# Order of the vector engine's expert-output scaling against its routing work for groups 2 and 3 in the expert stage

A Trainium2 kernel in raw Bass, reviewed for correctness before it was run.

## The reference

~~~python
import numpy as np
import jax
import jax.numpy as jnp
def _softmax(x, axis=-1):
    return jax.nn.softmax(x, axis=axis)
def _gelu(x):
    return jax.nn.gelu(x, approximate=True)
def _silu(x):
    return jax.nn.silu(x)
def _sigmoid(x):
    return jax.nn.sigmoid(x)
def _layernorm(x, axis=-1, eps=1e-05):
    m = jnp.mean(x, axis=axis, keepdims=True)
    v = jnp.var(x, axis=axis, keepdims=True)
    return (x - m) / jnp.sqrt(v + eps)
def _scatter_add(tgt, idx, src, axis=0):
    return tgt.at[idx].add(src)
def _segment_sum(src, seg, n):
    return jax.ops.segment_sum(src, seg, n)
kernel_name = 'mk_sandwich_d2_jaxref_r8_a190e8'
def setup_inputs(seed: int=0):
    np.random.seed(seed)
    _w = jnp.asarray
    def _L0_attn_setup():
        import jax, jax.numpy as jnp
        import numpy as np
        NUM_HEADS = 1
        LN_EPS = 1e-05
        key = jax.random.key(seed)
        ks = jax.random.split(key, 4)
        B, L, D = (8, 512, 128)
        x = jax.random.normal(ks[0], (B, L, D), dtype=jnp.float32)
        qkv_w = jax.random.normal(ks[1], (3 * D, D), dtype=jnp.float32) * np.float32(np.sqrt(1.0 / D))
        qkv_b = jnp.zeros((3 * D,), dtype=jnp.float32)
        proj_w = jax.random.normal(ks[2], (D, D), dtype=jnp.float32) * np.float32(np.sqrt(1.0 / D))
        proj_b = jnp.zeros((D,), dtype=jnp.float32)
        return {'x': x, 'norm_w': jnp.ones((D,), dtype=jnp.float32), 'norm_b': jnp.zeros((D,), dtype=jnp.float32), 'qkv_w': qkv_w, 'qkv_b': qkv_b, 'proj_w': proj_w, 'proj_b': proj_b}
    _L0_attn_in = _L0_attn_setup()
    def _L0_ffn_setup():
        import jax, jax.numpy as jnp
        import numpy as np
        EPS = 1e-08
        def _ternary_linear(x, w):
            alpha = jnp.mean(jnp.abs(w))
            w_t = jnp.sign(w) * (jnp.abs(w) > 0.5 * alpha).astype(w.dtype)
            w_q = w + jax.lax.stop_gradient(w_t - w)
            d = x.shape[-1]
            rms = jnp.sqrt(jnp.sum(x * x, axis=-1, keepdims=True)) / jnp.sqrt(jnp.asarray(d, x.dtype))
            x_norm = x / (rms + EPS)
            return jnp.einsum('bsd,fd->bsf', x_norm, w_q)
        key = jax.random.key(seed)
        k1, k2, k3 = jax.random.split(key, 3)
        d_model, d_ff = (128, 512)
        B, S = (4, 512)
        x = jax.random.normal(k1, (B, S, d_model), dtype=jnp.float32)
        w_up = jax.random.normal(k2, (d_ff, d_model), dtype=jnp.float32) * 0.02
        w_down = jax.random.normal(k3, (d_model, d_ff), dtype=jnp.float32) * 0.02
        return {'x': x, 'w_up': w_up, 'w_down': w_down}
    _L0_ffn_in = _L0_ffn_setup()
    def _L1_attn_setup():
        import jax, jax.numpy as jnp
        import numpy as np
        HIDDEN = 128
        HEADS = 16
        HEAD_DIM = HIDDEN // HEADS
        ROPE_BASE = 10000.0
        def _rope_cos_sin(seq_len, dim):
            inv_freq = 1.0 / ROPE_BASE ** (jnp.arange(0, dim, 2, dtype=jnp.float32) / dim)
            t = jnp.arange(seq_len, dtype=jnp.float32)
            freqs = jnp.einsum('i,j->ij', t, inv_freq)
            emb = jnp.concatenate([freqs, freqs], axis=-1)
            return (jnp.cos(emb), jnp.sin(emb))
        def _apply_rope(x, cos, sin):
            x1, x2 = (x[..., 0::2], x[..., 1::2])
            c = cos[..., :x1.shape[-1]]
            s = sin[..., :x1.shape[-1]]
            return jnp.concatenate([x1 * c - x2 * s, x1 * s + x2 * c], axis=-1)
        key = jax.random.key(seed)
        ks = jax.random.split(key, 9)
        B, S = (4, 256)
        lim = 1.0 / np.sqrt(HIDDEN)
        def lin(kw, kb):
            W = jax.random.uniform(kw, (HIDDEN, HIDDEN), jnp.float32, -lim, lim)
            b = jax.random.uniform(kb, (HIDDEN,), jnp.float32, -lim, lim)
            return (W, b)
        Wq, bq = lin(ks[0], ks[1])
        Wk, bk = lin(ks[2], ks[3])
        Wv, bv = lin(ks[4], ks[5])
        Wo, bo = lin(ks[6], ks[7])
        x = jax.random.normal(ks[8], (B, S, HIDDEN), jnp.float32)
        return {'x': x, 'Wq': Wq, 'bq': bq, 'Wk': Wk, 'bk': bk, 'Wv': Wv, 'bv': bv, 'Wo': Wo, 'bo': bo}
    _L1_attn_in = _L1_attn_setup()
    def _L1_ffn_setup():
        import math
        import jax, jax.numpy as jnp
        import numpy as np
        E = 24
        def layer_norm(x, w, b, eps=1e-06):
            m = x.mean(-1, keepdims=True)
            v = x.var(-1, keepdims=True)
            return (x - m) / jnp.sqrt(v + eps) * w + b
        def top2_dispatch(x, Wg, C):
            logits = x @ Wg
            gates = jax.nn.softmax(logits, axis=-1)
            idx1 = jnp.argmax(gates, axis=-1)
            m1 = jax.nn.one_hot(idx1, E, dtype=x.dtype)
            masked = jnp.where(m1 > 0, -jnp.inf, logits)
            idx2 = jnp.argmax(masked, axis=-1)
            m2 = jax.nn.one_hot(idx2, E, dtype=x.dtype)
            loc1 = jnp.cumsum(m1, axis=0) - m1
            loc2 = jnp.cumsum(m2, axis=0) - m2 + jnp.sum(m1, axis=0, keepdims=True)
            m1 = m1 * (loc1 < C)
            m2 = m2 * (loc2 < C)
            g1 = jnp.sum(gates * m1, axis=-1)
            g2 = jnp.sum(gates * m2, axis=-1)
            denom = jnp.maximum(g1 + g2, 1e-09)
            g1, g2 = (g1 / denom, g2 / denom)
            p1 = jnp.sum(loc1 * m1, axis=-1).astype(jnp.int32)
            p2 = jnp.sum(loc2 * m2, axis=-1).astype(jnp.int32)
            c1 = g1[:, None, None] * m1[:, :, None] * jax.nn.one_hot(p1, C, dtype=x.dtype)[:, None, :]
            c2 = g2[:, None, None] * m2[:, :, None] * jax.nn.one_hot(p2, C, dtype=x.dtype)[:, None, :]
            combine = c1 + c2
            dispatch = (combine > 0).astype(x.dtype)
            return (combine, dispatch)
        def moe_apply(x, combine, dispatch, W, b):
            disp = jnp.einsum('sec,sd->ecd', dispatch, x)
            h = jnp.einsum('ecd,edf->ecf', disp, W) + b[:, None, :]
            return jnp.einsum('sec,ecf->sf', combine, h)
        b, seq, d_in, d_hid = (4, 256, 128, 512)
        ks = jax.random.split(jax.random.key(seed), 6)
        s = 0.02
        return {'x': jax.random.normal(ks[0], (b, seq, d_in), dtype=jnp.float32), 'Wg': jax.random.normal(ks[1], (d_in, E), dtype=jnp.float32) * s, 'W1': jax.random.normal(ks[2], (E, d_in, d_hid), dtype=jnp.float32) * s, 'b1': jnp.zeros((E, d_hid), dtype=jnp.float32), 'W2': jax.random.normal(ks[3], (E, d_hid, d_in), dtype=jnp.float32) * s, 'b2': jnp.zeros((E, d_in), dtype=jnp.float32), 'ln_hid_w': jnp.ones((4, d_hid), dtype=jnp.float32), 'ln_hid_b': jnp.zeros((4, d_hid), dtype=jnp.float32), 'ln_out_w': jnp.ones((d_in,), dtype=jnp.float32), 'ln_out_b': jnp.zeros((d_in,), dtype=jnp.float32)}
    _L1_ffn_in = _L1_ffn_setup()
    _d = {'L0_attn_x': _L0_attn_in['x'], 'L0_attn_norm_w': _L0_attn_in['norm_w'], 'L0_attn_norm_b': _L0_attn_in['norm_b'], 'L0_attn_qkv_w': _L0_attn_in['qkv_w'], 'L0_attn_qkv_b': _L0_attn_in['qkv_b'], 'L0_attn_proj_w': _L0_attn_in['proj_w'], 'L0_attn_proj_b': _L0_attn_in['proj_b'], 'L0_ffn_w_up': _L0_ffn_in['w_up'], 'L0_ffn_w_down': _L0_ffn_in['w_down'], 'L1_attn_Wq': _L1_attn_in['Wq'], 'L1_attn_bq': _L1_attn_in['bq'], 'L1_attn_Wk': _L1_attn_in['Wk'], 'L1_attn_bk': _L1_attn_in['bk'], 'L1_attn_Wv': _L1_attn_in['Wv'], 'L1_attn_bv': _L1_attn_in['bv'], 'L1_attn_Wo': _L1_attn_in['Wo'], 'L1_attn_bo': _L1_attn_in['bo'], 'L1_ffn_Wg': _L1_ffn_in['Wg'], 'L1_ffn_W1': _L1_ffn_in['W1'], 'L1_ffn_b1': _L1_ffn_in['b1'], 'L1_ffn_W2': _L1_ffn_in['W2'], 'L1_ffn_b2': _L1_ffn_in['b2'], 'L1_ffn_ln_hid_w': _L1_ffn_in['ln_hid_w'], 'L1_ffn_ln_hid_b': _L1_ffn_in['ln_hid_b'], 'L1_ffn_ln_out_w': _L1_ffn_in['ln_out_w'], 'L1_ffn_ln_out_b': _L1_ffn_in['ln_out_b']}
    _x0 = _d['L0_attn_x']
    _d['L0_attn_x'] = jax.random.normal(jax.random.fold_in(jax.random.key(seed), 1), (4, 1024, 128), dtype=_x0.dtype)
    del _x0
    return _d
def reference(L0_attn_x, L0_attn_norm_w, L0_attn_norm_b, L0_attn_qkv_w, L0_attn_qkv_b, L0_attn_proj_w, L0_attn_proj_b, L0_ffn_w_up, L0_ffn_w_down, L1_attn_Wq, L1_attn_bq, L1_attn_Wk, L1_attn_bk, L1_attn_Wv, L1_attn_bv, L1_attn_Wo, L1_attn_bo, L1_ffn_Wg, L1_ffn_W1, L1_ffn_b1, L1_ffn_W2, L1_ffn_b2, L1_ffn_ln_hid_w, L1_ffn_ln_hid_b, L1_ffn_ln_out_w, L1_ffn_ln_out_b):
    def _L0_attn_ref(x, norm_w, norm_b, qkv_w, qkv_b, proj_w, proj_b):
        import jax, jax.numpy as jnp
        import numpy as np
        NUM_HEADS = 1
        LN_EPS = 1e-05
        B, L, D = x.shape
        H = NUM_HEADS
        mu = jnp.mean(x, axis=-1, keepdims=True)
        var = jnp.mean(jnp.square(x - mu), axis=-1, keepdims=True)
        h = (x - mu) / jnp.sqrt(var + LN_EPS) * norm_w + norm_b
        qkv = h @ qkv_w.T + qkv_b
        qkv = qkv.reshape(B * H, L // H, 3, D)
        q, k, v = (qkv[..., 0, :], qkv[..., 1, :], qkv[..., 2, :])
        scale = np.float32(1.0 / np.sqrt(L // H))
        w = jax.nn.softmax(jnp.einsum('ncq,nck->nqk', q, k * scale), axis=2)
        a = jnp.einsum('nqk,nck->ncq', w, v)
        a = a.reshape(B, L, D)
        return a @ proj_w.T + proj_b + x
    def _L0_ffn_ref(x, w_up, w_down):
        import jax, jax.numpy as jnp
        import numpy as np
        EPS = 1e-08
        def _ternary_linear(x, w):
            alpha = jnp.mean(jnp.abs(w))
            w_t = jnp.sign(w) * (jnp.abs(w) > 0.5 * alpha).astype(w.dtype)
            w_q = w + jax.lax.stop_gradient(w_t - w)
            d = x.shape[-1]
            rms = jnp.sqrt(jnp.sum(x * x, axis=-1, keepdims=True)) / jnp.sqrt(jnp.asarray(d, x.dtype))
            x_norm = x / (rms + EPS)
            return jnp.einsum('bsd,fd->bsf', x_norm, w_q)
        h = jax.nn.gelu(_ternary_linear(x, w_up), approximate=False)
        return _ternary_linear(h, w_down)
    def _L1_attn_ref(x, Wq, bq, Wk, bk, Wv, bv, Wo, bo):
        import jax, jax.numpy as jnp
        import numpy as np
        HIDDEN = 128
        HEADS = 16
        HEAD_DIM = HIDDEN // HEADS
        ROPE_BASE = 10000.0
        def _rope_cos_sin(seq_len, dim):
            inv_freq = 1.0 / ROPE_BASE ** (jnp.arange(0, dim, 2, dtype=jnp.float32) / dim)
            t = jnp.arange(seq_len, dtype=jnp.float32)
            freqs = jnp.einsum('i,j->ij', t, inv_freq)
            emb = jnp.concatenate([freqs, freqs], axis=-1)
            return (jnp.cos(emb), jnp.sin(emb))
        def _apply_rope(x, cos, sin):
            x1, x2 = (x[..., 0::2], x[..., 1::2])
            c = cos[..., :x1.shape[-1]]
            s = sin[..., :x1.shape[-1]]
            return jnp.concatenate([x1 * c - x2 * s, x1 * s + x2 * c], axis=-1)
        B, S, _ = x.shape
        scale = HEAD_DIM ** (-0.5)
        def proj(W, b):
            y = jnp.einsum('bsd,ed->bse', x, W) + b
            return y.reshape(B, S, HEADS, HEAD_DIM).transpose(0, 2, 1, 3)
        q = proj(Wq, bq)
        k = proj(Wk, bk)
        v = proj(Wv, bv)
        cos, sin = _rope_cos_sin(S, HEAD_DIM)
        cos = cos[None, None]
        sin = sin[None, None]
        q = _apply_rope(q, cos, sin) * scale
        k = _apply_rope(k, cos, sin)
        attn = jnp.einsum('bhsd,bhtd->bhst', q, k)
        attn = jax.nn.softmax(attn, axis=-1)
        out = jnp.einsum('bhst,bhtd->bhsd', attn, v)
        out = out.transpose(0, 2, 1, 3).reshape(B, S, HIDDEN)
        return jnp.einsum('bsd,ed->bse', out, Wo) + bo
    def _L1_ffn_ref(x, Wg, W1, b1, W2, b2, ln_hid_w, ln_hid_b, ln_out_w, ln_out_b):
        import math
        import jax, jax.numpy as jnp
        import numpy as np
        E = 24
        def layer_norm(x, w, b, eps=1e-06):
            m = x.mean(-1, keepdims=True)
            v = x.var(-1, keepdims=True)
            return (x - m) / jnp.sqrt(v + eps) * w + b
        def top2_dispatch(x, Wg, C):
            logits = x @ Wg
            gates = jax.nn.softmax(logits, axis=-1)
            idx1 = jnp.argmax(gates, axis=-1)
            m1 = jax.nn.one_hot(idx1, E, dtype=x.dtype)
            masked = jnp.where(m1 > 0, -jnp.inf, logits)
            idx2 = jnp.argmax(masked, axis=-1)
            m2 = jax.nn.one_hot(idx2, E, dtype=x.dtype)
            loc1 = jnp.cumsum(m1, axis=0) - m1
            loc2 = jnp.cumsum(m2, axis=0) - m2 + jnp.sum(m1, axis=0, keepdims=True)
            m1 = m1 * (loc1 < C)
            m2 = m2 * (loc2 < C)
            g1 = jnp.sum(gates * m1, axis=-1)
            g2 = jnp.sum(gates * m2, axis=-1)
            denom = jnp.maximum(g1 + g2, 1e-09)
            g1, g2 = (g1 / denom, g2 / denom)
            p1 = jnp.sum(loc1 * m1, axis=-1).astype(jnp.int32)
            p2 = jnp.sum(loc2 * m2, axis=-1).astype(jnp.int32)
            c1 = g1[:, None, None] * m1[:, :, None] * jax.nn.one_hot(p1, C, dtype=x.dtype)[:, None, :]
            c2 = g2[:, None, None] * m2[:, :, None] * jax.nn.one_hot(p2, C, dtype=x.dtype)[:, None, :]
            combine = c1 + c2
            dispatch = (combine > 0).astype(x.dtype)
            return (combine, dispatch)
        def moe_apply(x, combine, dispatch, W, b):
            disp = jnp.einsum('sec,sd->ecd', dispatch, x)
            h = jnp.einsum('ecd,edf->ecf', disp, W) + b[:, None, :]
            return jnp.einsum('sec,ecf->sf', combine, h)
        bsz, seq, d = x.shape
        H = 4
        n = seq // H
        S = bsz * n
        C = math.ceil(2 * S / E)
        xg = x.reshape(bsz, H, n, d).transpose(1, 0, 2, 3).reshape(H, S, d)
        def per_group(xf, lw, lb):
            combine, dispatch = top2_dispatch(xf, Wg, C)
            h = moe_apply(xf, combine, dispatch, W1, b1)
            h = layer_norm(h, lw, lb)
            h = jax.nn.relu(h)
            return moe_apply(h, combine, dispatch, W2, b2)
        out = jax.vmap(per_group)(xg, ln_hid_w, ln_hid_b)
        out = out.reshape(H, bsz, n, d).transpose(1, 0, 2, 3).reshape(bsz, seq, d)
        return layer_norm(out + x, ln_out_w, ln_out_b)
    x = L0_attn_x
    x = x + _layernorm(_L0_attn_ref(_layernorm(x, axis=-1), L0_attn_norm_w, L0_attn_norm_b, L0_attn_qkv_w, L0_attn_qkv_b, L0_attn_proj_w, L0_attn_proj_b), axis=-1)
    x = x + _layernorm(_L0_ffn_ref(_layernorm(x, axis=-1), L0_ffn_w_up, L0_ffn_w_down), axis=-1)
    x = x + _layernorm(_L1_attn_ref(_layernorm(x, axis=-1), L1_attn_Wq, L1_attn_bq, L1_attn_Wk, L1_attn_bk, L1_attn_Wv, L1_attn_bv, L1_attn_Wo, L1_attn_bo), axis=-1)
    x = x + _layernorm(_L1_ffn_ref(_layernorm(x, axis=-1), L1_ffn_Wg, L1_ffn_W1, L1_ffn_b1, L1_ffn_W2, L1_ffn_b2, L1_ffn_ln_hid_w, L1_ffn_ln_hid_b, L1_ffn_ln_out_w, L1_ffn_ln_out_b), axis=-1)
    return x
_drawn_inputs = setup_inputs
def setup_inputs(seed=0):
    import zlib
    import numpy as np
    out = dict(_drawn_inputs(seed))
    spreads = {'L0_attn_norm_w': (1.0, 0.2),
     'L0_attn_norm_b': (0.0, 0.1),
     'L0_attn_qkv_b': (0.0, 0.1),
     'L0_attn_proj_b': (0.0, 0.1),
     'L1_ffn_b1': (0.0, 0.1),
     'L1_ffn_b2': (0.0, 0.332),
     'L1_ffn_ln_hid_w': (1.0, 0.6),
     'L1_ffn_ln_hid_b': (0.0, 0.8),
     'L1_ffn_ln_out_w': (1.0, 0.2),
     'L1_ffn_ln_out_b': (0.0, 0.1)}
    factors = {'L1_attn_bq': 8.0, 'L1_attn_bk': 8.0}
    for name, (base, spread) in spreads.items():
        noise = np.random.default_rng([zlib.crc32(name.encode()), seed]).standard_normal(out[name].shape)
        drawn = base * np.exp(spread * noise) if base else spread * noise
        out[name] = jnp.asarray(drawn.astype(out[name].dtype))
    for name, factor in factors.items():
        out[name] = (out[name] * factor).astype(out[name].dtype)
    return out
~~~

## The kernel before

This version deadlocked:

~~~text
DeadlockException: Deadlock detected!
simulate(): machine quiescent with 51 timeline(s) still parked — deadlock:
  core 0 I-10319: parked on DeviceAcquire { device: Engine { engine: PE, component: WAIT_STAGE }, role: OTHER, parts: DeviceParts { mask: 65535, mode: 0 } }
  core 0 I-10319: parked on SemWait { wait: SyncWait { sync_type: semaphore, id: 221, ant_name: Some("x_map_read"), wait_mode: sem_ge_imm, wait_value: Some(3), wait_reg: None }, receive_overhead_ns: 29 }
  core 0 I-10320: parked on DeviceAcquire { device: Engine { engine: PE, component: WAIT_STAGE }, role: OTHER, parts: DeviceParts { mask: 65535, mode: 0 } }
  core 0 I-10321: parked on DeviceAcquire { device: Engine { engine: PE, component: WAIT_STAGE }, role: OTHER, parts: DeviceParts { mask: 65535, mode: 0 } }
  core 0 I-10322: parked on DeviceAcquire { device: Engine { engine: PE, component: WAIT_STAGE }, role: OTHER, parts: DeviceParts { mask: 65535, mode: 0 } }
  core 0 I-10323: parked on DeviceAcquire { device: Engine { engine: PE, component: WAIT_STAGE }, role: OTHER, parts: DeviceParts { mask: 65535, mode: 0 } }
  core 0 I-10324: parked on DeviceAcquire { device: Engine { engine: PE, component: WAIT_STAGE }, role: OTHER, parts: DeviceParts { mask: 65535, mode: 0 } }
  core 0 I-10325: parked on DeviceAcquire { device: Engine { engine: PE, component: WAIT_STAGE }, role: OTHER, parts: DeviceParts { mask: 65535, mode: 0 } }
[cut]
~~~

Parts that the change does not touch are left out, as marked.

~~~python
from contextlib import ExitStack
import numpy as np
import concourse.bass as bass
from concourse import mybir
F32 = mybir.dt.float32
BF16 = mybir.dt.bfloat16
I32 = mybir.dt.int32
ALU = mybir.AluOpType
ACT = mybir.ActivationFunctionType
AX = mybir.AxisListType
P = 128
B, L, D = 4, 1024, 128
T = B * L // P
TB = L // P
FF = 512
FC = FF // P
CH = 512
NCH = B * L // CH
EPS = 1e-5
LN_EPS = 1e-6
HEADS, HD = 16, 8
NQ = HEADS // 4
# ... lines 23 to 56 left out
def projection_weights(nc, R, ctx):
    for n, shape, d in (("wab", [P, 4, P], F32), ("wv", [P, P], F32), ("bab", [P, 4], F32), ("bv", [P, P], F32),
                        ("cs", [P, 2, L], F32), ("blk", [P, 32], BF16), ("pad", [HEADS, L], BF16)):
        R["b_" + n] = ctx.enter_context(nc.sbuf_tensor("b_" + n, shape, d))
    R["Z"] = ctx.enter_context(nc.sbuf_tensor("n_z", [P, TB, D], F32))
    R["ZT"] = ctx.enter_context(nc.sbuf_tensor("n_zt", [P, L], F32))
# ... lines 63 to 74 left out
def first_layers(nc, R, A, S):
    with ExitStack() as ctx:
        sb = lambda n, s, d=F32: ctx.enter_context(nc.sbuf_tensor(n, s, d))
        pb = lambda n: ctx.enter_context(nc.psum_tensor(n, [P, 512], F32))
        used = []
        sem = lambda n: used.append(ctx.enter_context(nc.semaphore(n))) or used[-1]
        X, ident, ones = R["X"], R["ident"], R["ones"]
        Y = sb("a_y", [P, T, D])
        Z = sb("a_z", [P, T, D + 4])
        ZT = sb("a_zt", [P, B * L])
# ... lines 85 to 96 left out
        W = sb("a_w", [P, B, P])
# ... lines 98 to 122 left out
        H = sb("f_h", [P, 2, FC, CH])
        SQ = sb("f_sq", [P, 3, FC, CH])
# ... lines 125 to 705 left out
SCALE = float(HD) ** -0.5
MAX_SHIFT = 20.0
SPLIT_Q = (0, 1, 2, 0, 1, 0)
SPLIT_K = (2, 1, 0, 1, 0, 0)
RUNS = ((0, 3), (3, 2), (5, 1))
ROW_SHIFT = 8 * len(SPLIT_Q)
ROWS_QK = ROW_SHIFT + 3
ROWS_N = 64 + HEADS
# ... lines 714 to 727 left out
DMAS_Q = 2 * len(RUNS)
DMAS_K = 2 * len(RUNS)
UNITS = B * NQ
def second_projections(nc, R, A, S):
    with ExitStack() as ctx:
        sb = lambda n, s, d=F32: ctx.enter_context(nc.sbuf_tensor(n, s, d))
        pb = lambda n: ctx.enter_context(nc.psum_tensor(n, [P, 512], F32))
        used = []
        sem = lambda n: used.append(ctx.enter_context(nc.semaphore(n))) or used[-1]
# ... lines 737 to 739 left out
        Z = sb("b_z", [P, T - TB, D])
        ZT = sb("b_zt", [P, (B - 1) * L])
# ... lines 742 to 1078 left out
HB = 2 * B
HU = NQ
G = HU * TB
NX = 4
TH = TB // 2
LATE = ((6, 0, 0), (8, 1, 0), (22, 2, 1), (25, 3, 1))
RING = 3
# ... lines 1086 to 1093 left out
SLOTS = ring_slots()
BUFFER = {slot: n % RING for n, slot in enumerate(SLOTS)}
GR = 4
GT = T // GR
NE = 24
CAP = -(-2 * GT * P // NE)
ROWS = 96
EB = 4
NB = NE // EB
TPB = 3
NT = NB * TPB
NXS = 4
FLIGHT = 4
EARLY = 6
NR = 9
NGA = 4
UB = 6
UNROLLED = 4
SINGLE = UNROLLED * HU + 2
ROUTE_STEPS = {"places": (160, 162), "rows": ((170, 172), (181, 183)), "tiles": (173, 184)}
UP_STEPS = [s for s in range(186, G * HB) if s % TB in (2, 5, 7)][:UB * (TPB + 1)]
NST = 4
STAGES = ("x0 x1 x2 x3 x4 x5 x6 x7 x8 x9 "
# ... lines 1117 to 1120 left out
LENGTH = {"x": TPB, "h": TPB, "y": 2}
FIRST = {s: sum(LENGTH[q[0]] for q in STAGES[:i]) for i, s in enumerate(STAGES)}
# ... lines 1123 to 1303 left out
class LateChain:
# ... lines 1305 to 1333 left out
    def output_normed(self):
        SO = self.R["SO"]
# ... lines 1336 to 1371 left out
def second_scores(nc, R, A, S, DR):
    with ExitStack() as ctx:
        sb = lambda n, s, d=F32: ctx.enter_context(nc.sbuf_tensor(n, s, d))
        sem = lambda n: ctx.enter_context(nc.semaphore(n))
        Q, K, qk_in = R["Q"], R["K"], R["qk_in"]
        V4 = [sb(f"s_v{i}", [P, TB, 4, 32]) for i in range(2)]
        E = [sb(f"s_e{i}", [P, 4, CH]) for i in range(4)]
        AS = [sb(f"s_as{i}", [P, CH]) for i in range(2)]
        rec = sb("s_rec", [P, 4, 4])
        OT = sb("s_ot", [P, CH])
# ... lines 1382 to 1385 left out
        W = Routes(room, 2)
        bf, bd = room.take(FF + D), room.take(FF + D)
        bsum = room.take(1)
        pS = [ctx.enter_context(nc.psum_tensor(f"s_ps{i}", [P, 2 * CH], F32)) for i in range(RING)]
        acc = [ctx.enter_context(nc.psum_tensor(f"s_acc{i}", [P, CH], F32)) for i in range(2)]
# ... lines 1391 to 1394 left out
        XT = R["V"][:, 0:NQ].rearrange("p n t e -> p (n t e)")[:, 0:TPB * P]
# ... lines 1396 to 1405 left out
        LOAD = 16 * (DMAS_Q + DMAS_K + 2)
# ... lines 1407 to 1794 left out
def expert_layers(nc, R, A, DR):
    with ExitStack() as ctx:
        sb = lambda n, s, d=F32: ctx.enter_context(nc.sbuf_tensor(n, s, d))
        pb = lambda n: ctx.enter_context(nc.psum_tensor(n, [P, 512], F32))
        sem = lambda n: ctx.enter_context(nc.semaphore(n))
        X, ident, W1, W2 = R["X"], R["ident"], R["W1"], R["W2"]
        IDX, G128, G96, take, BS, I3, lnh = R["IDX"], R["G128"], R["G96"], R["take"], R["BS"], R["I3"], R["lnh"]
        XS = R["XS"]
        kept = Room(R["qk"][:])
        XT = [kept.take(TPB * P) for i in range(2)]
        HT = [kept.take(TPB * P) for c in range(FC)]
        YS = [kept.take(EB, D)[0:ROWS], sb("e_ys1", [ROWS, EB, D])]
        HS = sb("e_hs", [P, NT, FF])
        YA = sb("e_ya", [P, GT, 2, D])
        values = R["V"][:].rearrange("p n t e -> p (n t e)")
        quarters = [values[:, i * FF:(i + 1) * FF] for i in range(B * TB * D // FF)]
        GA = quarters[0:NGA]
        places = [q.rearrange("p (t d) -> p t d", d=D) for q in quarters]
        base = lambda h, half, i: places[(0 if h == GR - 1 else NGA) + 2 * i + half]
        YN, XO = (lambda h, half: base(h, half, 0)), (lambda h, half: base(h, half, 1))
# ... lines 1815 to 1819 left out
        OT = space.take(CH)
        W = Routes(space, 1)
# ... lines 1822 to 1840 left out
        NU = GR * NB
        ACCUMULATED = (0, 1, 2, 3, 4, 5, 11, 17, 21, 22, 23)
        kept_adds = lambda t: sum(u // TPB not in ACCUMULATED for u in range(t))
        ROOTS = ((2, 0, EPS), (2, 1, LN_EPS), (2, 1, EPS), (3, 0, LN_EPS), (3, 0, EPS), (3, 1, LN_EPS), (3, 1, EPS))
# ... lines 1845 to 2051 left out
                    pe.wait_ge(R["rows_done"], h)
                map_products(nc, R, W, pM, h, range(2 * GT))
                last_products(nc, pe, R, W, pM, h)
            late = lambda i: late_products(nc, pe, R, OT, HB, i, pN[i % 2])
            for i in range(NX):
                late(i)
            pe.wait_ge(R["late_read"], HB * NX)
            for c in range(FC):
                h_transposes(0, c)
            pe.wait_ge(R["w2_in"], 48)
            for m in range(NU):
                for n in ahead_of(m):
                    up(n)
                if m and m % NB == 0:
                    for c in range(FC):
                        h_transposes(m, c)
                for c in range(FC):
                    down(m, c)
                    if m == 0 and c == FC - 1:
                        positions()
                        h_transposes(1, FC - 2)
                    if m % NB < NB - 1 and (m or c != FC - 2):
                        h_transposes(m + 1, c)
                if m == 0:
                    x_transposes(NB)
                for i, n in enumerate(beside(m)):
                    up(n)
                    if m < 2 and i == 0:
                        routes(m + 2)
        @block.scalar
        def _(act):
            def xt(n):
                act.wait_ge(xt_mm, n + 1 - UB)
                if n >= UB + 2:
                    act.wait_ge(h_mm, TPB * (n - UB - 1))
                nc.scalar.copy(XT[n % 2][:], pX[:, 0:TPB * P]).then_inc(xt_done, 1)
            def hidden(n):
                if n + 1 < NU:
                    xt(n + 1)
                for j in range(TPB):
                    m = n * TPB + j
                    act.wait_ge(h_mm, m + 1 - UB * TPB)
                    if n >= NR and j == 0:
                        act.wait_ge(hn_mm, FC * (n - NR + 1))
                    if n == NB and j == 0:
                        act.wait_ge(R["x_saved"], 16 * HB)
                        act.wait_ge(R["x_out"], 16 * HB)
                    nc.scalar.activation(row(m), pH[m % 2][:], ACT.Copy,
                                         scale=G128[:, n // NB, m % NT:m % NT + 1]).then_inc(hs_done, 1)
            def square(t):
                if t // TPB in ACCUMULATED:
                    landed(act, R, place("h", t // NT, t % NT))
                else:
                    act.wait_ge(add_done, kept_adds(t + 1))
                if t >= 1:
                    act.wait_ge(sq_done, t)
                nc.scalar.activation(squares, row(t), ACT.Square,
                                     accum_out=ssq[:, t % NT:t % NT + 1]).then_inc(sq_done, 1)
            def root(m):
                act.wait_ge(sq_done, TPB * (m + 1))
                ts = slice(m % NB * TPB, (m % NB + 1) * TPB)
                nc.scalar.activation(r1[:, ts], ssq[:, ts], ACT.Sqrt, bias=R["c_ln_eps"],
                                     scale=1.0 / FF).then_inc(std_done, 1)
            def std(m):
                for t in range(m * TPB, (m + 1) * TPB):
                    square(t)
                root(m)
            def relu(m, ahead):
                h = m // NB
                for c in range(FC):
                    k = FC * m + c
                    act.wait_ge(hn_mm, k + 1)
                    if m >= 1:
                        act.wait_ge(y_mm, FC * (m - 1) + c + 1)
                    src = pN[k % 2][:, 0:TPB * P].rearrange("p (j g s) -> p j g s", j=TPB, g=EB)
                    nc.scalar.activation(HT[c][:].rearrange("p (g j s) -> p j g s", g=EB, j=TPB), src,
                                         ACT.Relu, bias=lnh[:, 1, h, c:c + 1], scale=lnh[:, 0, h, c:c + 1]
                                         ).then_inc(ht_done, 1)
                    if ahead // NB == h and c < TPB:
                        square(ahead * TPB + c)
                        if c == TPB - 1:
                            root(ahead)
            act.wait_ge(R["late_mm"], HB * NX - 3)
            std(0)
            std(1)
            relu(0, NU)
            exponents(nc, act, R, 1)
            std(2)
            for j in range(NB):
                if j < NB - 1:
                    relu(j + 1, j + 3)
                if j == 0:
                    xt(NB)
                for n in beside(j):
                    hidden(n)
            for h in range(1, GR):
                m = h * NB
                for n in ahead_of(m)[0:1]:
                    hidden(n)
                std(m)
                for n in ahead_of(m)[1:]:
                    hidden(n)
                std(m + 1)
                relu(m, NU)
                std(m + 2)
                for j in range(NB):
                    if j < NB - 1:
                        relu(m + j + 1, m + j + 3)
                    for n in beside(m + j):
                        hidden(n)
            for i, (h, half, eps) in enumerate(ROOTS):
                ts = slice(half * GT // 2, (half + 1) * GT // 2)
                act.wait_ge(ov_done, i + 1)
                nc.scalar.activation(or1[:, ts], ov[:, ts], ACT.Sqrt, bias=R["c_ln_eps" if eps == LN_EPS else "c_eps"],
                                     scale=1.0 / D).then_inc(od_done, 1)
        @block.vector
        def _(v):
            c = Chain(v, vs)
            chain = LateChain(nc, v, c, R, OT, [pN[i % 2] for i in range(NX)])
            choice = Choice(nc, v, c, R, W, 1)
            def added(m):
                if m in ACCUMULATED:
                    return
                if m < UB:
                    v.wait_ge(own_in[m], 16 * TPB)
                for t in range(m * TPB, (m + 1) * TPB):
                    landed(v, R, place("h", t // NT, t % NT))
                    nc.vector.tensor_tensor(row(t), row(t), GA[kept_adds(t) % NGA], ALU.add).then_inc(add_done, 1)
            def normed(m):
                ts = slice(m % NB * TPB, (m % NB + 1) * TPB)
                v.wait_ge(std_done, m + 1)
                c.run(nc.vector.reciprocal(r1[:, ts], r1[:, ts]))
                for t in range(m * TPB, (m + 1) * TPB):
                    y = nc.vector.tensor_scalar(row(t), row(t), r1[:, t % NT:t % NT + 1], None, ALU.mult)
                y.then_inc(n_done, 1)
            def result(m):
                h, eb = m // NB, m % NB
                v.wait_ge(y_mm, FC * (m + 1))
                if m >= 2:
                    v.wait_ge(ys_out[m % 2], 16 * (m // 2))
                nc.vector.tensor_tensor(YS[m % 2][:], pY[m % 2][0:ROWS, :].rearrange("p (e d) -> p e d", e=EB),
                                        G96[0:ROWS, h, eb * EB:(eb + 1) * EB].unsqueeze(2).broadcast_to([ROWS, EB, D]),
                                        ALU.mult).then_inc(ys_done, 1)
            def normalise(h, half, eps):
                n = GT // 2
                ts = slice(half * n, (half + 1) * n)
                for i in range(n):
                    c.mark(nc.vector.bn_stats(sto[:, half * n + i, :], YN(h, half)[:, i, :]))
                c.wait()
                last = finish_stats(nc, c, sto[:, ts, :], omean[:, ts], ov[:, ts], ot1[:, ts], ot2[:, ts], D)
                if (h, half, eps) in ROOTS:
                    last.then_inc(ov_done, 1)
                    v.wait_ge(od_done, ROOTS.index((h, half, eps)) + 1)
                    c.run(nc.vector.reciprocal(or1[:, ts], or1[:, ts]))
                else:
                    c.run(last)
                    rsqrt(nc, c, ov[:, ts], or1[:, ts], ot1[:, ts], 1.0 / D, eps)
                for i in range(n):
                    y, t = YN(h, half)[:, i, :], half * n + i
                    c.mark(nc.vector.tensor_scalar(y, y, omean[:, t:t + 1], or1[:, t:t + 1], ALU.subtract, ALU.mult))
                c.wait()
            def collected(h, half):
                y, ya = YN(h, half), YA[:, half * GT // 2:(half + 1) * GT // 2, :, :]
                v.wait_ge(yn_in[half], 64 * (h + 1))
                for j in range(GT * half, GT * half + GT):
                    landed(v, R, place("y", h, j))
                c.run(nc.vector.tensor_tensor(y, y, ya[:, :, 0, :], ALU.add))
                nc.vector.tensor_tensor(y, y, ya[:, :, 1, :], ALU.add).then_inc(ya_read, 1)
            def summed(h, half):
                v.wait_ge(ya_read, 2 * h + half + 1)
                normalise(h, half, LN_EPS)
            def output(h, half):
                y, x = YN(h, half), XO(h, half)
                for k, op in ((0, ALU.mult), (1, ALU.add)):
                    c.run(nc.vector.tensor_tensor(y, y, lno[:, k:k + 1, :].broadcast_to([P, GT // 2, D]), op))
                normalise(h, half, EPS)
                nc.vector.tensor_tensor(x, x, y, ALU.add).then_inc(o_done, 1)
            p = HB - 1
            chain.read(p, 0)
            chain.read(p, 1)
            chain.output_statistics(p)
            chain.inverse_deviation()
            chain.output_normed()
            chain.residual(p)
            chain.inverse_deviation()
            chain.normed(p)
            chain.read(p, 2)
            normed(0)
            chain.read(p, 3)
            normed(1)
            chain.choices(p)
            choice.prefixes()
            choice.positions(2, pM)
            choice.positions(3, pM)
            choice.gates()
            normed(2)
            result(0)
            choice.values()
            choice.spread(2)
            normed(3)
            result(1)
            choice.map_rows(2, pM)
            choice.last_rows(2, pM)
            choice.spread(3)
            normed(4)
            result(2)
            choice.map_rows(3, pM)
            choice.last_rows(3, pM)
            normed(5)
            result(3)
            result(4)
            added(NB)
            result(NB - 1)
            v.wait_ge(w_in, 16)
            for h in range(1, GR - 1):
                m = h * NB
                added(m + 1)
                normed(m)
                added(m + 2)
                normed(m + 1)
                if h == 2:
                    collected(0, 1)
                    summed(0, 1)
                added(m + 3)
                normed(m + 2)
                result(m)
                if h == 2:
                    output(0, 1)
                added(m + 4)
                normed(m + 3)
                result(m + 1)
                added(m + 5)
                normed(m + 4)
                if h == 2:
                    collected(1, 0)
                    summed(1, 0)
                result(m + 2)
                normed(m + 5)
                if h == 1:
                    collected(0, 0)
                    summed(0, 0)
                if h == 2:
                    output(1, 0)
                result(m + 3)
                if h == 1:
                    output(0, 0)
                if h == 2:
                    collected(1, 1)
                result(m + 4)
                added(m + 6)
                result(m + 5)
            m = (GR - 1) * NB
            added(m + 1)
            normed(m)
            added(m + 2)
            normed(m + 1)
            added(m + 3)
            normed(m + 2)
            result(m)
            summed(1, 1)
            added(m + 4)
            normed(m + 3)
            result(m + 1)
            output(1, 1)
            added(m + 5)
            normed(m + 4)
            result(m + 2)
            normed(m + 5)
            result(m + 3)
            collected(2, 0)
            summed(2, 0)
            result(m + 4)
            collected(2, 1)
            result(m + 5)
            output(2, 0)
            summed(2, 1)
            output(2, 1)
            for half in range(2):
                collected(3, half)
                summed(3, half)
                output(3, half)
SIGNALS = ("x_saved", "late_mm", "late_read", "yb_done", "x_out", "ex_ready", "ex_done", "pf_done", "pos_mm", "pos_read", "iota_done",
           "tok_done", "hot_done", "map_mm", "map_read", "last_mm", "rows_done", "ln_in", "w2_in")
def build(nc, A, out):
    with ExitStack() as ctx:
        sb = lambda n, s, d=F32: ctx.enter_context(nc.sbuf_tensor(n, s, d))
        consts = sb("consts", [P, 8])
        R = {
            "X": sb("x_res", [P, T, D]), "ident": sb("ident", [P, P]), "ones": sb("ones", [P, P]),
            "c_eps": consts[:, 0:1], "c_eps2": consts[:, 1:2], "c_ln_eps": consts[:, 2:3],
        }
        flag = sb("flag", [1, 8], I32)
        R["flag"] = flag[0:1, 0:1]
        R["V"] = sb("v_all", [P, UNITS, TB, 32])
        S = {n: nc.dram_tensor(f"parts_{n}", (B, 2, count, P // 2, L), BF16, kind="Internal").ap()
             for n, count in (("q", 3), ("k", 3))}
        S["sh"] = nc.dram_tensor("shifts", (B, 3, HEADS, L), BF16, kind="Internal").ap()
        R["qk"] = sb("qk", [P, 3 * L])
        kept = Room(R["qk"][:])
        R["K"], R["Q"] = ([kept.take(2, n, dtype=BF16) for i in range(2)] for n in (L, CH))
        for n in ("ones_in", "pad_out"):
            R[n] = ctx.enter_context(nc.semaphore("b_" + n))
        for n, count in (("qk_in", 2), ("part_out", 4), ("shift_out", B)):
            R[n] = [ctx.enter_context(nc.semaphore(f"b_{n}{i}")) for i in range(count)]
        for n in ("proj_in", "pad_done"):
            R[n] = ctx.enter_context(nc.semaphore("b_" + n))
        with ExitStack() as weights:
            projection_weights(nc, R, weights)
            with nc.sbuf_tensor("up_t", [P, FF], F32) as R["up_t"], nc.sbuf_tensor("down_t", [P, FF], F32) as R["down_t"]:
                first_layers(nc, R, A, S)
            second_projections(nc, R, A, S)
        R["w_in"] = ctx.enter_context(nc.semaphore("experts_in"))
        for n in SIGNALS:
            R[n] = ctx.enter_context(nc.semaphore("x_" + n))
        R["st_out"] = [ctx.enter_context(nc.semaphore(f"st_out{i}")) for i in range(NST)]
        R["landed"] = [ctx.enter_context(nc.semaphore(f"landed{i}")) for i in range(FLIGHT)]
        R["W1"], R["W2"] = sb("w_1", [P, NE, FF]), sb("w_2", [P, NE, FC, D])
        R["x_tokens"] = [nc.dram_tensor(f"x_tokens{i}", (T // 2, P, D), F32, kind="Internal").ap() for i in range(2)]
        R["x_rows"] = nc.dram_tensor("x_rows", (T, P, D), F32, kind="Internal").ap()
        R["EX"] = sb("gate_exponents", [P, GR, B, 2, NE + 1])[:]
        R["eidx"], R["quarter"] = (sb(n, [P, GR, B, 2, 2])[:] for n in ("experts_chosen", "quarter"))
        R["iota"] = sb("iota", [P, NE])[:]
        R["onesb"], R["before"] = (R["ones"][:, i * P // 2:(i + 1) * P // 2].bitcast(BF16) for i in range(2))
        R["IDX"], R["G128"], R["G96"] = sb("rows_of", [P, GR, 2, NT], I32), sb("gate_of", [P, GR, NT]), sb("gate_96", [P, GR, NE])
        R["take"], R["lnh"] = sb("take", [P, T, 2], I32), sb("ln_hid", [P, 2, GR, FC])
        R["XS"] = [sb(f"x_in{i}", [P, TPB, D]) for i in range(NXS)]
        R["BS"], R["I3"] = sb("bias_split", [P, FF + D], BF16), sb("expert_hot", [P, NE], BF16)
        R["O"], R["SO"] = sb("l_o", [P, TH, D]), sb("l_so", [P, TH, D])
        R["wo"], R["bo"], R["wg"] = sb("l_wo", [P, P]), sb("l_bo", [P, P]), sb("l_wg", [P, NE])
        R["l_lg"], R["l_st"] = sb("l_lg", [P, TH, NE]), sb("l_st", [P, TH, 6])
        R["l_small"] = [sb(f"l_s{i}", [P, TH])[:] for i in range(5)]
        R["l_top"], R["l_ix"] = sb("l_top", [P, TH, 8]), sb("l_ix", [P, TH, 8], mybir.dt.uint32)
        R["l_low"] = sb("l_low", [P, TH, 2], mybir.dt.uint32)
        DR = {"out": out,
              "h": [nc.dram_tensor(f"h_rows{h}", (NT, P, FF), F32, kind="Internal").ap() for h in range(GR)],
              "y": [nc.dram_tensor(f"y_rows{h}", (NE, ROWS, D), F32, kind="Internal").ap() for h in range(GR)]}
        second_scores(nc, R, A, S, DR)
        expert_layers(nc, R, A, DR)
def layout(inputs):
    a = {k: np.asarray(v) for k, v in inputs.items()}
    f = lambda z: np.ascontiguousarray(z, dtype=np.float32)
    w, bq = a["L0_attn_qkv_w"], a["L0_attn_qkv_b"]
    got = {
        "x": f(a["L0_attn_x"].reshape(B * L, D)),
        "wq_t": f(w[0:D].T), "wk_t": f(w[D:2 * D].T), "wv": f(w[2 * D:]), "wv_t": f(w[2 * D:].T),
        "proj_t": f(a["L0_attn_proj_w"].T),
        "norm_w": f(a["L0_attn_norm_w"][:, None]), "norm_b": f(a["L0_attn_norm_b"][:, None]),
        "bv": f(bq[2 * D:, None]),
        "rows": f(np.stack([bq[0:D], bq[D:2 * D], a["L0_attn_proj_b"]])[None]),
        "w_up": f(a["L0_ffn_w_up"].T),
        "w_down": f(a["L0_ffn_w_down"].T.reshape(FC, P, D).transpose(1, 0, 2).reshape(P, FF)),
    }
    a2, dim, n, pair = np.meshgrid(range(2), range(8), range(4), range(2), indexing="ij")
    head = (4 * n + 2 * pair + a2).ravel()
    dim = dim.ravel()
    rows_a = 8 * head + 2 * (dim % 4) + dim // 4
    rows_b = 8 * head + 2 * (dim % 4) + 1 - dim // 4
    order = [("Wq", "bq", rows_a), ("Wq", "bq", rows_b), ("Wk", "bk", rows_a), ("Wk", "bk", rows_b)]
    got["w_ab"] = f(np.stack([a["L1_attn_" + w][r].T for w, _, r in order], axis=1))
    got["b_ab"] = f(np.stack([a["L1_attn_" + c][r] for _, c, r in order], axis=1))
    inv = (np.float32(1) / np.power(np.float32(10000), np.arange(0, HD, 2, dtype=np.float32) / np.float32(HD)))
    angle = np.outer(np.arange(L, dtype=np.float32), inv).astype(np.float32)
    sign = np.where(dim < 4, -1, 1).astype(np.float32)[:, None]
    got["cos_sin"] = f(np.stack([np.cos(angle)[:, dim % 4].T, sign * np.sin(angle)[:, dim % 4].T], axis=1))
    got["head_sum"] = ((8 * a2 + 2 * n + pair).reshape(P, 1) == np.arange(32)).astype(mybir.dt.np(BF16))
    got["minus_ones"] = np.full((3, 2 * L), -1, mybir.dt.np(BF16))
    got["wv1_t"] = f(a["L1_attn_Wv"].T)
    got["bv1"] = f(a["L1_attn_bv"])
    got["wo_t"] = f(a["L1_attn_Wo"].T)
    got["bo"] = f(a["L1_attn_bo"])
    got["w_gate"] = f(a["L1_ffn_Wg"])
    got["w1"] = f(a["L1_ffn_W1"])
    got["w2"] = f(a["L1_ffn_W2"])
    got["b12"] = np.zeros((P, FF + D), np.float32)
    for q in range(3):
        got["b12"][32 * q:32 * q + NE] = np.concatenate([a["L1_ffn_b1"], a["L1_ffn_b2"]], axis=1)
    ln = np.stack([a["L1_ffn_ln_hid_w"], a["L1_ffn_ln_hid_b"]])
    got["ln_hid"] = f(ln.reshape(2, GR, FC, P).transpose(3, 0, 1, 2))
    got["ln_out"] = f(np.stack([a["L1_ffn_ln_out_w"], a["L1_ffn_ln_out_b"]]))
    return got
def kernel(**inputs):
    import concourse.bacc as bacc
    from concourse.bass_utils import run_bass_kernel_spmd as run
    nc = bacc.Bacc("TRN2", target_bir_lowering=False, num_devices=1)
    arrays = layout(inputs)
    A = {k: nc.dram_tensor(f"in_{k}", z.shape, mybir.dt.from_np(z.dtype), kind="ExternalInput").ap()
         for k, z in arrays.items()}
    out = nc.dram_tensor("out_x", (B * L, D), F32, kind="ExternalOutput").ap()
    build(nc, A, out)
    r = run(nc, [{f"in_{k}": z for k, z in arrays.items()}], core_ids=[0])
    return r.results[0]["out_x"].reshape(B, L, D)
~~~

## The change

While group 0 goes through its second expert layer, the vector engine also finishes the routing of groups 2 and 3, taking turns with the tensor engine over the PSUM tile `pM`. The change places `result(1)` after the map and last rows of group 2 and the spread of group 3, and `result(2)` after the map and last rows of group 3. The vector stream then follows the tensor stream, which runs `routes(2)` before `down(1, c)` and `routes(3)` before `down(2, c)`. The arithmetic of every step stays as it was.

~~~diff
--- before.py
+++ after.py
@@ -2248,16 +2248,16 @@
             result(0)
             choice.values()
             choice.spread(2)
             normed(3)
-            result(1)
             choice.map_rows(2, pM)
             choice.last_rows(2, pM)
             choice.spread(3)
+            result(1)
             normed(4)
-            result(2)
             choice.map_rows(3, pM)
             choice.last_rows(3, pM)
+            result(2)
             normed(5)
             result(3)
             result(4)
             added(NB)
~~~

## The check

The check is the build for the chip, then a run in the instruction-level simulator with its race detector on. The run must end, and the outputs must be finite and agree with the reference within bounds. The ways it can end:

A. it passes
B. a data race: two accesses to the same memory (SBUF, PSUM or DRAM) that nothing orders, a PSUM bank conflict among them
C. a semaphore race: a wait that different increments can meet, or an increment or clear that is not ordered with a wait and can change what the wait sees
D. deadlock or hang: instructions wait on each other for ever, whether the build finds the cycle, the simulator stops, or the run times out
E. NaN or inf turns up in an output or on the way
F. wrong values: finite, but they differ from the reference by more than the check allows
G. a read of memory that was never written or still holds another tile's data, or an access out of bounds
H. the build refuses the kernel: no space, an operand or instruction that the hardware rules do not allow, or a check of the builder such as low-precision accumulation
I. the chip stops the program with an error

## The review, before the run

**The old cycle.** The tensor engine is parked on `x_map_read` >= 3, the read of group 2's map after groups 0 and 1. That places it inside `routes(2)`, called at m = 0 by `if m < 2 and i == 0: routes(m + 2)`. The vector engine had `result(1)` before `choice.map_rows(2, pM)`. `result(1)` waits `y_mm` >= FC*2 = 8, but the tensor engine had issued only `down(0, c)`, so `y_mm` was 4. `result(2)` before `map_rows(3)` formed the same cycle: it needs 12, while `routes(3)` precedes `down(2, c)`.

**Routing of group 2, new order.**
- Vector runs `normed(3)`, `map_rows(2)`, `last_rows(2)`, `spread(3)`, then `result(1)`.
- `normed(3)` waits `std_done` >= 4, set by `root(3)` inside `relu(1, 3)`. That needs `h_transposes(1, 0..2)`, all issued at m = 0 before the first `up`, and `y_mm` up to 3. Neither needs `routes(2)`.
- `map_rows(2)` then raises `map_read` to 3, `last_products` proceeds, and `last_rows(2)` follows.
- The tensor engine goes on to `down(1, c)`, so `y_mm` reaches 8 and `result(1)` runs.

**Routing of group 3.**
- `spread(3)` is ahead of `result(1)`, so the products of `routes(3)` have their input.
- `normed(4)` waits `std_done` >= 5, from `relu(2, 4)`. That needs `h_transposes(2, c)` and `y_mm` up to 8, both issued in trip m = 1 before `beside(1)`. `h_transposes(2, c)` needs `normed(2)`, long past.
- `map_rows(3)` then gives `map_read` 4, `last_rows(3)` completes, the tensor engine enters m = 2, and `result(2)` gets `y_mm` = 12.

**Output buffers.** With two `pY` banks, `down(2)` should need `result(0)`, `down(3)` `result(1)` and `down(4)` `result(2)`. All three come before the vector engine waits for those products. `result(2)` also waits `ys_out[0]` >= 16, the store of `result(0)`. Stores keep the order 0, 1, 2, so their counts do not change.

**Later steps.** `normed(5)` needs `root(5)` in `relu(3, 5)`, hence `h_transposes(3, c)` at m = 2 and `n_done` 4 from `normed(3)`. From `result(3)` on, the stream is as before.

**PSUM.** `pM` is written by map products, read by `map_rows`, written by last products, read by `last_rows`, then written for group 3. The waits on `map_mm`, `map_read`, `last_mm` and `rows_done` separate these phases. The Trainium skill's "PSUM — Partial Sum Buffer" requires exclusion per bank and quadrant, not only per address. `result` reads `pY`, a different tile, so moving it adds no access to `pM`.

**SBUF and chain.** `result(1)` and `result(2)` read `G96[0:ROWS, 0, ...]`, while routing of groups 2 and 3 should fill slices 2 and 3. They write `YS[1]` and `YS[0]`, and use no `Chain` scratch. The relative order of `map_rows(2)`, `last_rows(2)`, `spread(3)`, `map_rows(3)` is unchanged, so reuse of the single `W = Routes(space, 1)` is as designed.

**Semaphores.** No increment is added, removed or moved between engines. `ys_done`, `map_read`, `rows_done` and `n_done` each still rise in index order.

**Shapes and numerics.** Operands and operation order within each result are unchanged. The parked run shows that the build and allocation already passed.

**Least trust.** The bodies of `routes`, `beside`, `Choice`, the extra hidden rows and the Pool `STAGES` order are not shown. `beside(1)` must be non-empty or `routes(3)` is never called. The gather queue must not wait for a later result before feeding an early `up`. Everything after `routes(2)` was unreached in the parked run, so a second fault there, such as `space` overlapping a live row, would appear only now. No visible line supports one.

Chances: A 70%, B 9%, C 3%, D 11%, E 1%, F 4%, G 1%, H 1%, I 0%.

Forecast: A.

## The result

The version passed the check.

## Why

**Why it ends.** The earlier run stopped with the tensor engine on `x_map_read`, `wait_value: Some(3)`. Only the order of the vector stream differs in this version, and it passes, so that order was the cause.

**The earlier cycle, in code order.**
- Tensor engine, trip m = 0: `down(0, c)` for four values of c, then `beside(0)`, where `if m < 2 and i == 0: routes(m + 2)` calls `routes(2)`. `down(1, c)` comes only in trip m = 1.
- Vector engine, old order: `result(1)`, then `choice.map_rows(2, pM)`.
- The vector engine waited in `result(1)`: `v.wait_ge(y_mm, FC * (m + 1))` asks for 8 at m = 1, and `y_mm` could reach only 4. The tensor engine, inside `routes(2)`, waited for the map read that stood behind that wait.

The vector engine's own parked line is cut from the printed message. Its place in the cycle follows from the code and from the pass. That value 3 means group 2 fits one `map_read` increment per group; no printed line shows the increment.

**The new order, group 2.** `normed(3)` stands before `map_rows(2)` and must not need trip m = 1. It waits for `std_done` 4, from `relu(1, 3)`, which asks for `hn_mm` up to 7 and `y_mm` up to 3 before its root. All four `h_transposes(1, c)` and all of `down(0, c)` are issued in trip m = 0 before `routes(2)`. `map_rows(2)` can then run, the tensor engine reaches `down(1, c)`, and `result(1)` gets its 8.

**The new order, group 3.** `routes(3)` is called in trip m = 1, after `down(1, c)` and `h_transposes(2, c)`. `normed(4)` needs `relu(2, 4)`: `hn_mm` up to 11 and `y_mm` up to 7, both available by then. `map_rows(3)` follows, trip m = 2 begins, and `result(2)` gets its 12.

**Slips that would have broken it (not run).**
- Leaving `result(2)` before `map_rows(3)`: it asks for 12 while `y_mm` stands at 8, and `down(2, c)` lies behind `routes(3)`. The same cycle returns one group later.
- Moving `normed(4)` above `map_rows(2)`: it needs `hn_mm` of at least 9, and `h_transposes(2, 0)` lies behind `routes(2)`.
- Moving `normed(5)` above `map_rows(3)`: it needs `hn_mm` 13 and more, from trip m = 2.

**Data.** `result(2)` still waits `ys_out[0]` >= 16 before it writes `YS[0]` again. Results 0, 1, 2 keep their order, so the store counts do not move. `result` reads `pY`, not `pM`, and `G96` at h = 0. The run with the race detector on and the comparison with the reference both passed.

**Not settled.** No run shows whether `result(1)` had to go behind `last_rows(2)` and `spread(3)` as well. By the printed waits, `map_rows(2)` is the step it had to follow. The inner waits of `map_products` and `last_products` cannot be checked from the lines above, and the cost in time is not measured.

## On a chip

No chip run is shown. The Trainium skill's page "PSUM — Partial Sum Buffer" says that two engines on one bank and quadrant at once raise an error and can return wrong data, so the turns over `pM` and `pY` rest there on the kernel's semaphores. The code fixes the order of steps but says nothing of their duration on silicon.

## The review in hindsight

The forecast was right. The deciding step was to set both streams side by side with numbers: `y_mm` at 4 against the 8 that `result(1)` asks for, and 8 against 12 for `result(2)`. It then checked that the transposes and the `y_mm` counts behind `normed(3)` and `normed(4)`, which still stand before the map reads, do not come from behind `routes(2)` and `routes(3)` respectively. Without that check the move of the two results alone would not have shown the absence of a cycle.

One number is loose. For `normed(4)` the review asks for "`y_mm` up to 8". `root(4)` is issued in `relu(2, 4)` at c = 2, where the wait is FC * 1 + 3 = 7. The conclusion does not change, since trip m = 1 supplies all 8 before `routes(3)`.

The review also says that `spread(3)` ahead of `result(1)` gives `routes(3)` its input. The body of `spread` is not shown, and that order is not needed to avoid the cycle: the one wait in `result(1)` is for `down(1, c)`, which precedes `routes(3)`.

## What to carry to other kernels

When steps move within one engine's stream, write the other engines' streams beside it and give each wait the count its producers can have reached at that point. A wait for a later trip's product must not stand before a step that the producer needs in order to reach that trip. When one such inversion is found, look for the same shape in the next group: here `result(1)` and `result(2)` both had it, while the printed stop shows only the wait for value 3. Check the steps that stay in front as well, as with `normed(3)` and `normed(4)`.
